# A change to a kernel

A Trainium2 kernel in raw Bass. Each change is traced through the code before it is run; then its result is given, and at the end why.

## The inputs

From the reference program:

~~~python
kernel_name = 'mk_lm_tower_d1_tok_ids1024_r4_413bc0'
~~~

The reference program's inputs, by name, type and shape:

~~~text
x: int32 [8, 512]
L0_tok_embed_table: float32 [500, 256]
L0_tok_conv_w: float32 [256, 1, 31]
L0_tok_conv_b: float32 [256]
L0_attn_w_qkv: float32 [256, 3072]
L0_attn_w_out: float32 [1024, 256]
L0_attn_b_out: float32 [256]
L0_ffn_router_w: float32 [8, 256]
L0_ffn_w1: float32 [256, 3072]
L0_ffn_w2: float32 [3072, 256]
~~~

## The kernel

This version passes the check below. Parts that the changes do not touch are left out, as marked.

~~~python
from contextlib import ExitStack
from dataclasses import dataclass
from typing import Callable
import concourse.bass as bass
from concourse import mybir
F32 = mybir.dt.float32
F32R = mybir.dt.float32r
BF16 = mybir.dt.bfloat16
I32 = mybir.dt.int32
U32 = mybir.dt.uint32
ALU = mybir.AluOpType
ACT = mybir.ActivationFunctionType
AX = mybir.AxisListType.X
P = 128
BATCHES, SEQ, DIM = 8, 512, 256
TOKENS = BATCHES * SEQ
# ... lines 17 to 23 left out
CG = P // BLK
# ... lines 25 to 34 left out
VC = -(-VOCAB // P)
PICKED = 14
HOTS = 12
GATHERED = BLK - PICKED
EXPERTS = 8
NARROW_W, MAXW = 256, 512
WIDTHS = [NARROW_W] * 4 + [MAXW] * 4
NARROW = sum(w == NARROW_W for w in WIDTHS)
WIDE = EXPERTS - NARROW
FC = MAXW // P
TOPK = 2
QROWS = TOKENS + P
FILLER_ROW = EXPERTS * QROWS
ROW = DIM + 2
TILES = TOKENS * TOPK // P + EXPERTS - 1
AHEAD = 2
SLOTS = 8
# ... lines 52 to 57 stand in the diff
class Programs:
    sync: Callable
    gpsimd: Callable
    scalar: Callable
    vector: Callable
    tensor: Callable
    queued: object = None
    stored: object = None
class Batch:
    def __init__(self, n, par, half):
        self.n, self.par, self.half = n, par, half
    def nth(self, per, k):
        return self.n * per + k
    def is_first(self, count):
        return self.n < count
class Dispatch:
    def __init__(self, sbuf, sem):
        self.filler = sbuf("filler", [P, ROW])
        self.filler_at = sbuf("filler_at", [P, FILLERS, 2], I32)
        self.count = sbuf("count", [P, EXPERTS])
        self.count_i = sbuf("count_i", [P, EXPERTS], I32)
        self.tiles = sbuf("tiles", [P, EXPERTS])
        self.upto = sbuf("upto", [P, EXPERTS, EXPERTS])
        self.end = sbuf("end", [P, EXPERTS])
        self.end_i = sbuf("end_i", [P, EXPERTS], I32)
# ... lines 83 to 88 stand in the diff
def wait_apart(engine, sem, value, passed):
    engine.wait_ge(sem, value)
    engine.sem_inc(passed, 1)
def unless_none(fn):
    def part(b, *args):
        if b is not None:
            fn(b, *args)
    return part
def head_at(a, r):
    return 4 * (a // 2) + 2 * r + a % 2
def on_all(vector):
    return vector.partition_broadcast(P)
def tower(nc, x, embeddings, conv_w, conv_b, w_qkv, w_out, b_out, router_w, w1, w2, out):
    top = ExitStack()
    with top:
        bank = [top.enter_context(nc.psum_tensor(f"bank{i}", [P, 512], F32)) for i in range(8)]
        def sem(name):
            return top.enter_context(nc.semaphore(name))
        def sbuf(stack, name, shape, dt=F32):
            return stack.enter_context(nc.sbuf_tensor(name, shape, dt))
# ... lines 109 to 112 left out
        base = sbuf(top, "base", [P, EXPERTS])
        base0 = sbuf(top, "base0", [P, EXPERTS])
        store = sbuf(top, "store", [P, 3, TOTAL_W])
        table = Dispatch(lambda *args: sbuf(top, *args), sem)
        w1_first = sbuf(top, "w1_first", [P, 2, EXPERTS * MAXW], F32R)
        wqk_hi, wqk_lo = (w1_first[:, n].rearrange("p (k n) -> p k n", k=KC) for n in range(2))
        with ExitStack() as early:
            second_half = sbuf(early, "second_half", [P, 2 * EXPERTS * MAXW])[:]
        w1_second = sbuf(top, "w1_second", [P, 2, EXPERTS * MAXW], F32R)
        w1_parts = (w1_first, w1_second)
        w1_hi_ready, w1_lo_ready, w1_zero = (sem(n) for n in ("w1_hi_ready", "w1_lo_ready", "w1_zero"))
# ... lines 124 to 126 left out
        with ExitStack() as attn_ctx:
# ... lines 128 to 135 left out
            with ExitStack() as ctx:
                attending = attend(nc, ctx, sem, bank, ident, base, base0, rw_t, w1, w2, h_d, store, h_in, loaded, h_stored, raw_in,
                       table, queue_d, out, second_half, wqk_hi, wqk_lo, wv_t, wo, bo_all,
                       w1_parts, w1_hi_ready, w1_lo_ready, w1_zero)
        with ExitStack() as ctx:
            expert_work = experts(nc, ctx, sem, bank, ident, store, raw_in, table, queue_d, out, w1_parts, w1_lo_ready,
                                  w1_zero, attending.queued, attending.stored)
# ... lines 143 to 163 left out
def convolve(nc, ctx, sem, bank, ident, x, embeddings, conv_w, conv_b, w_qkv, w_out, b_out,
             taps_d, store, h_in, loaded, router_w, rw_t, w1_first, second_half, wqk_hi, wqk_lo, wv_t, wo, bo_all):
    def sbuf(name, shape, dt=F32):
        return ctx.enter_context(nc.sbuf_tensor(name, shape, dt))
    ids = sbuf("ids", [P, BLK], I32)
    rows = second_half.rearrange("p (i c) -> p i c", c=DIM)
# ... lines 170 to 183 left out
    words = store[:].rearrange("p a n -> p (a n)")[:, 0:VC * DIM].rearrange("p (k c) -> p k c", k=VC)
# ... lines 185 to 212 left out
    def by_rows(src, dst):
        parts = [(src[:, 0:INNER], dst[:, 0:INNER])]
        for r in range(2):
            parts.append((src[:, INNER:].rearrange("p (j r x d) -> p r j x d", r=2, x=2, d=DH)[:, r],
                          dst[:, INNER:].rearrange("p (j x r d) -> p r j x d", r=2, x=2, d=DH)[:, r]))
        return parts
    with nc.Block() as block:
# ... lines 220 to 250 left out
        def _(pool):
            nc.gpsimd.memset(ident[:], 0.0).then_inc(ident_zero, 1)
            pool.wait_ge(ident_zero, 1)
            nc.gpsimd.affine_select(out=ident[:], in_=ident[:], compare_op=ALU.not_equal, fill=1.0, base=0,
                                    pattern=[[-1, P]], channel_multiplier=1).then_inc(ident_ready, 1)
            nc.gpsimd.iota(word_no[:], [[P, VC]], base=0, channel_multiplier=1,
                           allow_small_or_imprecise_dtypes=True).then_inc(word_no_ready, 1)
            pool.wait_ge(ids_in, 16)
            for i in range(GATHERED):
                pool.indirect_dma_start(out=rows[:, BLK - 1 - i, :], out_offset=None, in_=embeddings,
# ... lines 261 to 268 left out
        def _(act):
            whole = VOCAB // P
            act.dma_start(words[:, 0:whole], embeddings[0:whole * P].rearrange("(k p) c -> p k c", p=P)
                          ).then_inc(words_in, 16)
            act.wait_ge(words_zero, 1)
            act.dma_start(words[0:VOCAB - whole * P, whole], embeddings[whole * P:VOCAB]).then_inc(words_in, 16)
            act.wait_ge(zeros_ready, 1)
            nc.scalar.activation(touched[:], zeros[:], ACT.Copy)
            def make_banded(q, first=0, upto=CG):
                if first == 0:
# ... lines 279 to 281 left out
                for c in range(first, upto):
# ... lines 283 to 286 left out
            def take_picked(pair):
                act.wait_ge(picked_psum, pair + 1)
                at = PICKED - 2 - 2 * pair
                nc.scalar.activation(rows[:, at:at + 2, :], bank[pair][:].rearrange("p (n c) -> p n c", n=2),
                                     ACT.Copy).then_inc(picked, 1)
            act.wait_ge(words_in, 32)
            for n in range(2):
                nc.scalar.activation(words_hi[:, 2 * n:2 * n + 2], words[:, 2 * n:2 * n + 2], ACT.Copy
# ... lines 295 to 315 left out
        def _(dve):
            nc.vector.memset(words[:, VC - 1], 0.0).then_inc(words_zero, 1)
# ... lines 318 to 323 left out
            nc.vector.tensor_reduce(same_ch[:], ident[:].rearrange("p (i c) -> p c i", c=CG), AX, ALU.add
                                    ).then_inc(masks_ready, 1)
            nc.vector.tensor_reduce(tail_rows[:], ident[:, P - CG * PAD:P], AX, ALU.add).then_inc(masks_ready, 1)
            nc.vector.tensor_reduce(head_rows[:], ident[:, 0:P - CG * PAD], AX, ALU.add).then_inc(masks_ready, 1)
# ... lines 328 to 336 left out
            def split_words(n):
                dve.wait_ge(words_hi_ready, n + 1)
                k = slice(2 * n, 2 * n + 2)
                nc.vector.tensor_tensor(words_lo[:, k], words[:, k], words_hi[:, k].bitcast(F32), ALU.subtract
                                        ).then_inc(words_lo_ready, 1)
            def take_turned(s):
                dve.wait_ge(rows_turned, s + 1)
                src = bank[s % 4][:].rearrange("p (g s b) -> p g s b", g=4, s=NBLK)
                dst = turned[:, s % 4]
                nc.vector.tensor_copy(dst[:, :, 1:NBLK], src[:, :, 1:NBLK])
                nc.vector.tensor_scalar(dst[:, :, 0], src[:, :, 0], head_rows[:, 0:1], None, ALU.mult)
                nc.vector.tensor_scalar(dst[:, :, NBLK], src[:, :, 0], tail_rows[:, 0:1], None, ALU.mult
                                        ).then_inc(turned_ready, 1)
            def add_bias(s):
# ... lines 351 to 354 left out
                dst = h[:].rearrange("p o (c g) -> p g c o", c=CG)[:, 4 * s:4 * s + 4]
                bias = cb_all[:].rearrange("p (c g) -> p g c", c=CG)[:, 4 * s:4 * s + 4].unsqueeze(3
                    ).to_broadcast([P, 4, CG, BLK])
                nc.vector.tensor_tensor(dst, src, bias, ALU.add).then_inc(conv_added, 1)
# ... lines 359 to 382 left out
        def _(pe):
            def turn(s):
# ... lines 385 to 388 left out
                for g in range(4):
                    last = nc.tensor.transpose(bank[s % 4][:, P * g:P * g + P],
                                               rows.rearrange("p i (c g) -> p g (i c)", c=CG)[:, 4 * s + g],
# ... lines 392 to 414 left out
            def pick(n):
                pe.wait_ge(hot_ready, n + 1)
                upper = DIM * (1 - n % 2)
                for part, words_part in enumerate((words_hi, words_lo)):
                    if n == 0:
                        pe.wait_ge(words_lo_ready if part else words_hi_ready, 2)
                    for k in range(VC):
                        last = nc.tensor.matmul(bank[n // 2][:, upper:upper + DIM], hot[:, n % HOTS, k],
                                                words_part[:, k], start=(part == 0 and k == 0),
                                                stop=(part == 1 and k == VC - 1))
# ... lines 425 to 452 left out
                conv(s)
def raw_piece(weights, n):
    w1, w2 = weights
    if n < KC:
        return w1.rearrange("(k p) n -> k p n", p=P)[n]
    return w2.rearrange("(h c p) n -> h p c n", p=P, h=2)[n - KC]
def raw_place(store, n):
    return store[:, n % 3] if n < KC else store[:, n % 3].rearrange("p (c n) -> p c n", n=DIM)
def stored_h(store, b):
    return store[b::BATCHES].rearrange("p a n -> p (a n)")[:, 0:BLK * DIM]
def store_h(sp, h_d, store, b):
    return sp.dma_start(h_d.rearrange("(b s o) c -> s b (o c)", b=BATCHES, o=BLK)[:, b], stored_h(store, b))
def piece(store, n, dst):
# ... lines 466 to 480 stand in the diff
    def sbuf(name, shape, dt=F32):
        return ctx.enter_context(nc.sbuf_tensor(name, shape, dt))
    res = sbuf("res", [P, 2, TT, DIM])
    xn = sbuf("xn", [P, TT, DIM])
    xt_hi = sbuf("xt_hi", [P, 2, KC, SEQ], F32R)
    xt_lo = sbuf("xt_lo", [P, 2, KC, SEQ], F32R)
    q = second_half.rearrange("p (b t n) -> p b t n", b=2, t=TT)
    q_max = sbuf("q_max", [P, 2, 8])
    q_sum = sbuf("q_sum", [P, 2, 8])
    q_inv = sbuf("q_inv", [P, 2, 2 * TT, 8])
    k_negmax = sbuf("k_negmax", [P, PAIRS])
    k_exps = sbuf("k_exps", [P, 2, SEQ])
    k_sum = sbuf("k_sum", [P, 2, PAIRS])
# ... lines 494 to 522 left out
    before = sbuf("before", [P, P], BF16)
    every = sbuf("every", [P, P], BF16)
    expert_no = sbuf("expert_no", [P, EXPERTS])
    token_no = sbuf("token_no", [P, TT])
    stored = [sem(f"stored{i}") for i in range(2)]
    consts_pool = sem("consts_pool")
# ... lines 529 to 544 left out
    QK_USES, Q_UNITS, TAIL_USES = 2 + 2 * TT + PAIRS, 2 * TT, 12
# ... lines 546 to 552 left out
    def steps(engine, step):
        batches = [Batch(n, n % 2, n // 2) for n in range(BATCHES)]
        def at(n):
            return batches[n] if 0 <= n < BATCHES else None
        for n in range(-1, BATCHES + 2):
            step(at(n), at(n - 1), at(n + 1), at(n - 2))
    def sync(sp):
        @unless_none
        def load(b):
# ... lines 562 to 574 left out
            if b.is_first(3) and b.n == 2:
# ... lines 576 to 582 left out
                sp.dma_start(queue_d[FILLER_ROW:, :].bitcast(I32).rearrange("(k p) n -> p k n", p=P)[:, :, DIM:],
# ... lines 584 to 586 left out
            sp.wait_ge(res_added, b.nth(2, 2))
            sp.dma_start(out[b.n * SEQ:b.n * SEQ + SEQ, :].rearrange("(p t) c -> p t c", t=TT), res[:, b.par]
                         ).then_inc(stored[b.par], 16)
        def step(b, prev, nxt, old):
            load(nxt)
            store_h2(prev)
        steps(sp, step)
        sp.wait_ge(w1_lo_ready, 1)
        sp.dma_start(raw_place(store, 3), raw_piece((w1, w2), 3)).then_inc(raw_in[3], 16)
        sp.wait_ge(table.ends_ready, 1)
        for e in range(EXPERTS):
            at = sp.value_load(table.end_i[0:1, e:e + 1], min_val=0, max_val=FILLER_ROW)
            sp.dma_start(queue_d[bass.ds(at, P), :], table.filler[:]).then_inc(table.filled, 16)
    def gpsimd(pool):
# ... lines 601 to 610 stand in the diff
                       allow_small_or_imprecise_dtypes=True).then_inc(consts_pool, 1)
        nc.gpsimd.iota(token_no[:], [[1, TT]], base=0, channel_multiplier=TT,
                       allow_small_or_imprecise_dtypes=True).then_inc(consts_pool, 1)
        nc.gpsimd.memset(table.filler[:], 0.0).then_inc(table.consts, 1)
        nc.gpsimd.memset(table.upto[:], 1.0).then_inc(table.consts, 1)
        nc.gpsimd.iota(table.tile_no[:], [[1, TABLE]], base=0, channel_multiplier=0,
                       allow_small_or_imprecise_dtypes=True).then_inc(table.consts, 1)
        pool.wait_ge(table.consts, 3)
        nc.gpsimd.affine_select(out=table.upto[:], in_=table.upto[:], compare_op=ALU.is_ge, fill=0.0, base=0,
                                pattern=[[1, EXPERTS], [-1, EXPERTS]], channel_multiplier=0
                                ).then_inc(table.consts, 1)
        nc.gpsimd.iota(table.filler[:].bitcast(I32)[:, DIM + 1:ROW], [[1, 1]], base=TOKENS, channel_multiplier=1
                       ).then_inc(table.filler_ready, 1)
        nc.gpsimd.memset(table.filler_at[:, :, 0], 0).then_inc(table.filler_ready, 1)
        nc.gpsimd.iota(table.filler_at[:, :, 1], [[P, FILLERS]], base=0, channel_multiplier=1
                       ).then_inc(table.filler_ready, 1)
        pool.wait_ge(consts_pool, 8)
        nc.gpsimd.affine_select(out=before[:], in_=before[:], compare_op=ALU.is_gt, fill=0.0, base=0,
                                pattern=[[1, P]], channel_multiplier=-1).then_inc(consts_pool, 1)
        @unless_none
        def residual(b):
# ... lines 632 to 637 left out
            nc.gpsimd.tensor_tensor(res[:, b.par], h_in[:, b.par],
                                    bo_all[:].unsqueeze(1).to_broadcast([P, TT, DIM]), ALU.add
                                    ).then_inc(res_ready, 1)
        def root(b, mv, ve, r, ready, mid, done):
            wait_apart(pool, ready, b.nth(1, 1), pool_passed)
            nc.gpsimd.tensor_scalar(ve[:], mv[:, :, 1], EPS, None, ALU.add).then_inc(mid, 1)
            pool.wait_ge(mid, b.nth(1, 1))
            nc.gpsimd.tensor_tensor(r[:], ve[:], minus_half[:], ALU.pow).then_inc(done, 1)
# ... lines 646 to 652 left out
        def q_norm(b, u):
            pool.wait_ge(q_inv_ready, b.nth(Q_UNITS, u + 1))
            v = q[:, b.par, u // 2, 512 * (u % 2):512 * (u % 2) + 512].rearrange("p (h d) -> p h d", d=DH)
            nc.gpsimd.tensor_tensor(v, v, q_inv[:, b.par, u].unsqueeze(2).to_broadcast([P, 8, DH]), ALU.mult
                                    ).then_inc(q_ready, 1)
        @unless_none
        def enqueue(b):
            wait_apart(pool, slots_ready, b.nth(1, 1), pool_passed)
            for c in range(TOPK):
                for t in range(TT):
                    pool.indirect_dma_start(
                        out=queue_d, in_=row[:, t, c, :], in_offset=None,
                        out_offset=bass.IndirectOffsetOnAxis(ap=slot[:, TT * c + t:TT * c + t + 1], axis=0)
                    ).then_inc(queued, 16)
        @unless_none
        def w1_pads(last):
            pool.wait_ge(qk_psum, BATCHES * QK_USES)
# ... lines 670 to 678 stand in the diff
                w1_pads(prev)
            q_norm(b, 0)
            q_norm(b, 1)
            q_norm(b, 2)
            q_norm(b, 3)
            q_norm(b, 4)
            q_norm(b, 5)
            q_norm(b, 6)
            q_norm(b, 7)
            root1(nxt)
            root2(prev)
            residual(nxt)
        steps(pool, step)
    def scalar(act):
        def copy(dst, src, waits, done):
            for s, v in waits:
                act.wait_ge(s, v)
            nc.scalar.activation(dst, src, ACT.Copy).then_inc(done, 1)
        @unless_none
        def xt_high(b, kk):
            copy(xt_hi[:, b.par, kk], qk_bank(kk)[:], [(qk_psum, b.nth(QK_USES, kk + 1))], xt_hi_ready)
# ... lines 700 to 724 left out
        def x2_take(b, kk):
            copy(x2_t[:, kk], tail_bank(9 + kk)[:], [(tail_psum, b.nth(TAIL_USES, 10 + kk))], x2t_ready)
# ... lines 727 to 735 left out
        def w1_high(last, kk):
            act.wait_ge(raw_in[kk], 16)
            act.wait_ge(qk_psum, BATCHES * QK_USES)
            act.wait_ge(tail_psum, last.nth(TAIL_USES, 2))
            for src, dst in piece(store, kk, w1_parts[kk][:, 0]):
                done = nc.scalar.activation(dst, src, ACT.Copy)
            done.then_inc(w1_hi_ready, 1)
        def step(b, prev, nxt, old):
# ... lines 744 to 781 left out
        steps(act, step)
    def vector(dve):
        dve.wait_ge(consts_pool, 9)
# ... lines 785 to 800 left out
        def ln_apply(b):
# ... lines 802 to 804 left out
            for t in range(TT):
                last = nc.vector.tensor_scalar(xn[:, t], h_in[:, b.par, t], mean_var[:, t, 0:1], rstd[:, t:t + 1],
                                               ALU.subtract, ALU.mult)
            last.then_inc(xn_ready, 1)
        @unless_none
        def xt_low(b, kk):
            dve.wait_ge(xt_hi_ready, b.nth(KC, kk + 1))
            nc.vector.tensor_tensor(xt_lo[:, b.par, kk], qk_bank(kk)[:], xt_hi[:, b.par, kk].bitcast(F32),
# ... lines 813 to 823 left out
        def q_total(b, u):
            dve.wait_ge(q_exp_ready, b.nth(Q_UNITS, u + 1))
            v = q[:, b.par, u // 2, 512 * (u % 2):512 * (u % 2) + 512].rearrange("p (h d) -> p h d", d=DH)
            link(nc.vector.tensor_reduce(q_sum[:, u % 2], v, AX, ALU.add), q_chain, b, Q_LINKS,
# ... lines 828 to 837 left out
        def context_take(b, n):
# ... lines 839 to 842 left out
            nc.vector.tensor_tensor(context[:, 4 * n:4 * n + 4],
                                    tail_bank(n)[:, 0:4 * DH].rearrange("p (a d) -> p a d", a=4),
                                    k_inv[:, 4 * n:4 * n + 4].unsqueeze(2).to_broadcast([P, 4, DH]), ALU.mult
# ... lines 846 to 852 left out
        def add_attention(b):
            dve.wait_ge(res_ready, b.nth(1, 1))
            for n in range(2):
                dve.wait_ge(tail_psum, b.nth(TAIL_USES, 8 + n))
                r = res[:, b.par, 2 * n:2 * n + 2]
                nc.vector.tensor_tensor(r, tail_bank(7 + n)[:].rearrange("p (t c) -> p t c", t=2), r, ALU.add
# ... lines 859 to 869 left out
        def ln2_apply(b):
# ... lines 871 to 873 left out
            for t in range(TT):
                last = nc.vector.tensor_scalar(row[:, t, :, 0:DIM],
                                               res[:, b.par, t].unsqueeze(1).to_broadcast([P, TOPK, DIM]),
                                               mean_var2[:, t, 0:1], rstd2[:, t:t + 1], ALU.subtract, ALU.mult)
            last.then_inc(row_ready, 1)
        @unless_none
        def route_best(b):
# ... lines 881 to 885 left out
            then(nc.vector.tensor_scalar(prob[:], prob[:], 1.0, None, ALU.add))
# ... lines 887 to 895 left out
            then(nc.vector.tensor_tensor(
                which[:], expert_no[:].unsqueeze(1).to_broadcast(full),
                best_atf[:].rearrange("p c t -> p (c t)").unsqueeze(2).to_broadcast(full), ALU.is_equal))
            nc.vector.tensor_tensor(counted[:].rearrange("p (t e) -> p t e", t=TT), which[:, 0:TT],
                                    which[:, TT:2 * TT], ALU.add).then_inc(counted_ready, 1)
            assert n[0] == BEST_LINKS, n[0]
        @unless_none
        def route_slots(b):
# ... lines 904 to 909 left out
            then(nc.vector.tensor_tensor(place[:], rank[:, 0:TT], base[:].unsqueeze(1).to_broadcast(
                [P, TT, EXPERTS]), ALU.add))
            then(nc.vector.tensor_tensor(base[:], rank[:, TT], base[:], ALU.add))
            then(nc.vector.tensor_tensor(top_sum[:], best[:, :, 0], best[:, :, 1], ALU.add))
            then(nc.vector.tensor_scalar(top_sum[:], top_sum[:], 1e-20, None, ALU.add))
            then(nc.vector.reciprocal(top_sum[:], top_sum[:]))
            nc.vector.tensor_tensor(row[:, :, :, DIM], best[:, :, 0:TOPK],
                                    top_sum[:].unsqueeze(2).to_broadcast([P, TT, TOPK]), ALU.mult)
            then(nc.vector.tensor_copy(row[:].bitcast(I32)[:, :, :, DIM + 1],
                                       token_no[:].unsqueeze(2).to_broadcast([P, TT, TOPK])))
            then(nc.vector.tensor_scalar(token_no[:], token_no[:], float(SEQ), None, ALU.add))
            for c in range(TOPK):
                last = nc.vector.tensor_tensor(placed[:, TT * c:TT * c + TT], which[:, TT * c:TT * c + TT],
                                               place[:], ALU.mult)
            then(last)
            then(nc.vector.tensor_reduce(slotf[:], placed[:], AX, ALU.add))
# ... lines 926 to 928 left out
        def w1_low(last, kk):
            dve.wait_ge(w1_hi_ready, kk + 1)
            hi, lo = (piece(store, kk, w1_parts[kk][:, part]) for part in range(2))
            for (src, high), (_, dst) in zip(hi, lo):
                done = nc.vector.tensor_tensor(dst, src, high.bitcast(F32), ALU.subtract)
            done.then_inc(w1_lo_ready, 1)
        def step(b, prev, nxt, old):
# ... lines 936 to 966 left out
            if b is None:
                w1_low(prev, 1)
            k_max(b, 4)
            k_max(b, 5)
            ln_apply(nxt)
            k_max(b, 6)
            k_max(b, 7)
            xt_low(nxt, 0)
            xt_low(nxt, 1)
        steps(dve, step)
        n = [0]
        def chained(ins):
            n[0] += 1
# ... lines 980 to 988 stand in the diff
        word2, word4 = taken(1, TABLE // 2), taken(1, TABLE // 4)
        chained(nc.vector.tensor_copy(table.end_i[:], base[:]))
        chained(nc.vector.tensor_tensor(table.count[:], base[:], base0[:], ALU.subtract))
        chained(nc.vector.tensor_scalar(table.count[:], table.count[:], float(P - 1), None, ALU.add))
        chained(nc.vector.tensor_copy(table.count_i[:], table.count[:]))
        nc.vector.tensor_scalar(table.count_i[:], table.count_i[:], 7, None, ALU.logical_shift_right
                                ).then_inc(table.ends_ready, 1)
        dve.wait_ge(table.ends_ready, 1)
        chained(nc.vector.tensor_copy(table.tiles[:], table.count_i[:]))
        dve.wait_ge(table.consts, 4)
        chained(nc.vector.tensor_tensor(upto_tiles, table.upto[:], table.tiles[:].unsqueeze(1).to_broadcast(
            [P, EXPERTS, EXPERTS]), ALU.mult))
        chained(nc.vector.tensor_reduce(table.end[:], upto_tiles, AX, ALU.add))
        full = [1, TABLE, EXPERTS]
        chained(nc.vector.tensor_tensor(passed, table.end[0:1].unsqueeze(1).to_broadcast(full),
                                     table.tile_no[:].unsqueeze(2).to_broadcast(full), ALU.is_le))
        chained(nc.vector.tensor_reduce(expert_f, passed, AX, ALU.add))
        chained(nc.vector.tensor_tensor(passed, passed, table.tiles[0:1].unsqueeze(1).to_broadcast(full),
                                        ALU.mult))
        chained(nc.vector.tensor_reduce(start_f, passed, AX, ALU.add))
        chained(nc.vector.tensor_tensor(start_f, table.tile_no[:], start_f, ALU.subtract))
        chained(nc.vector.tensor_scalar(start_f, start_f, float(P), None, ALU.mult))
        chained(nc.vector.scalar_tensor_tensor(out=start_f, in0=expert_f, scalar=float(QROWS), in1=start_f,
                                            op0=ALU.mult, op1=ALU.add))
        chained(nc.vector.tensor_copy(table.row_of[:], start_f))
# ... lines 1014 to 1020 stand in the diff
        pairs = word2.rearrange("p (n u) -> p n u", u=2)
        chained(nc.vector.scalar_tensor_tensor(out=word4, in0=pairs[:, :, 1], scalar=float(EXPERTS ** 2),
                                               in1=pairs[:, :, 0], op0=ALU.mult, op1=ALU.add))
        pairs = word4.rearrange("p (n u) -> p n u", u=2)
        nc.vector.scalar_tensor_tensor(out=table.word_of[:], in0=pairs[:, :, 1], scalar=float(EXPERTS ** 4),
                                       in1=pairs[:, :, 0], op0=ALU.mult, op1=ALU.add).then_inc(table.ready, 1)
    def tensor(pe):
        pe.wait_ge(consts_pool, 9)
        def first(b):
            return b.is_first(1)
        def qk_free(b, use):
            prev = use - 3
            if prev < 0:
                if first(b):
# ... lines 1035 to 1042 left out
        TAIL_READS = [(ctx_ready, 2, 1), (ctx_ready, 2, 2), (g_ready, 4, 1), (g_ready, 4, 2),
# ... lines 1044 to 1046 left out
        def tail_free(b, use):
            prev = use - 3
            if prev < 0 and first(b):
                return
            done, per, n = TAIL_READS[prev % TAIL_USES]
            pe.wait_ge(done, b.nth(per, n if prev >= 0 else n - per))
        @unless_none
        def xt(b, kk):
            pe.wait_ge(xn_ready, b.nth(1, 1))
            qk_free(b, kk)
            for t in range(TT):
                last = nc.tensor.transpose(qk_bank(kk)[:, P * t:P * t + P], xn[:, t, P * kk:P * kk + P], ident[:])
            last.then_inc(qk_psum, 1)
        def split_product(o, pairs):
            n = 0
            for lh, ll, rh, rl in pairs:
                for a, c in ((lh, rh), (lh, rl), (ll, rh)):
                    n += 1
                    last = nc.tensor.matmul(o, a, c, start=(n == 1), stop=(n == 3 * len(pairs)))
            return last
        @unless_none
        def q_unit(b, u):
# ... lines 1069 to 1073 left out
            split_product(qk_bank(2 + u)[:], [
                (xt_hi[:, b.par, kk, t:t + P], xt_lo[:, b.par, kk, t:t + P],
                 wqk_hi[:, kk, c:c + 512], wqk_lo[:, kk, c:c + 512]) for kk in range(KC)]
            ).then_inc(qk_psum, 1)
        @unless_none
        def k_unit(b, c):
            qk_free(b, 10 + c)
            w = slice(INNER + P * c, INNER + P * c + P)
            split_product(qk_bank(10 + c)[:], [
                (wqk_hi[:, kk, w], wqk_lo[:, kk, w], xt_hi[:, b.par, kk], xt_lo[:, b.par, kk])
                for kk in range(KC)]).then_inc(qk_psum, 1)
        @unless_none
        def k_turn(b, c):
            pe.wait_ge(k_exp_ready, b.nth(PAIRS, c + 1))
            if c >= 2 or not first(b):
# ... lines 1089 to 1123 left out
        def m_of(b):
            pe.wait_ge(g_ready, b.nth(4, 4))
            tail_free(b, 6)
            for kk in range(KC):
                for a in range(PAIRS):
                    last = nc.tensor.matmul(tail_bank(6)[:, DIM * kk:DIM * kk + DIM],
                                            wv_t[:, a, P * kk:P * kk + P], g[:, a],
# ... lines 1131 to 1133 left out
        def attention_of(b):
            pe.wait_ge(m_hi_ready, b.nth(1, 1))
            pe.wait_ge(m_lo_ready, b.nth(1, 1))
            for n in range(2):
                tail_free(b, 7 + n)
                for a in range(2):
                    t = P * (2 * n + a)
                    last = split_product(tail_bank(7 + n)[:, DIM * a:DIM * a + DIM], [
                        (xt_hi[:, b.par, kk, t:t + P], xt_lo[:, b.par, kk, t:t + P], m_hi[:, kk], m_lo[:, kk])
                        for kk in range(KC)])
                last.then_inc(tail_psum, 1)
        @unless_none
        def x2_turn(b):
            pe.wait_ge(row_ready, b.nth(1, 1))
            for kk in range(KC):
                tail_free(b, 9 + kk)
                for t in range(TT):
                    last = nc.tensor.transpose(tail_bank(9 + kk)[:, P * t:P * t + P],
                                               row[:, t, 0, P * kk:P * kk + P], ident[:])
                last.then_inc(tail_psum, 1)
        @unless_none
        def router(b):
            pe.wait_ge(x2t_ready, b.nth(KC, KC))
            tail_free(b, 11)
            for kk in range(KC):
                for t in range(TT):
                    last = nc.tensor.matmul(tail_bank(11)[COLS * t:COLS * t + COLS, 2 * P:3 * P], rw_t[:, kk],
                                            x2_t[:, kk, P * t:P * t + P], start=(kk == 0), stop=(kk == KC - 1),
# ... lines 1162 to 1177 left out
        def step(b, prev, nxt, old):
# ... lines 1179 to 1214 left out
        steps(pe, step)
    return Programs(sync, gpsimd, scalar, vector, tensor, queued, stored)
def experts(nc, ctx, sem, bank, ident, store, raw_in, table, queue_d, out, w1_parts, w1_lo_ready, w1_zero, queued, stored):
    def sbuf(name, shape, dt=F32):
        return ctx.enter_context(nc.sbuf_tensor(name, shape, dt))
    w2_hi = sbuf("w2_hi", [P, EXPERTS * FC, DIM], F32R)
    w2_lo = sbuf("w2_lo", [P, EXPERTS * FC, DIM], F32R)
    rows = sbuf("queue_rows", [P, SLOTS, ROW])
    x_hi = sbuf("x_hi", [P, 2, DIM], F32R)
    x_lo = sbuf("x_lo", [P, 2, DIM], F32R)
    relu = sbuf("relu", [P, 2, MAXW])
    act_w = sbuf("act_w", [P, 2, MAXW])
    a_hi = sbuf("a_hi", [P, 2, MAXW], F32R)
    a_lo = sbuf("a_lo", [P, 2, MAXW], F32R)
    y = sbuf("y", [P, RING, DIM])
    token_at = sbuf("token_at", [P, SLOTS], U32)
    rows_in = [sem(f"rows_in{i}") for i in range(SLOTS)]
    pads_zero = sem("pads_zero")
    w2_hi_ready, w2_lo_ready, x_turned, x_hi_ready, x_lo_ready, up_done, relu_ready, act_ready = (sem(n) for n in (
        "w2_hi_ready", "w2_lo_ready", "x_turned", "x_hi_ready", "x_lo_ready", "up_done", "relu_ready", "act_ready"))
    act_turned, a_hi_ready, a_lo_ready, down_done, y_ready, may_add = (sem(n) for n in (
        "act_turned", "a_hi_ready", "a_lo_ready", "down_done", "y_ready", "may_add"))
    row_used, sp_passed = (sem(n) for n in ("row_used", "sp_passed"))
    added = [sem(f"added{i}") for i in range(RING)]
    def adds_before(turn, u):
        return turn * (SLOTS // RING) + u // RING
    def attention_left(engine):
        for s in stored:
            engine.wait_ge(s, 16 * BATCHES // 2)
# ... lines 1244 to 1257 stand in the diff
                for j in range(first, first + TURN):
                    step(words, j // SLOTS, j % SLOTS, NARROW_W)
    def sync(sp):
        sp.wait_ge(table.ready, 1)
        sp.wait_ge(table.filled, 16 * (EXPERTS + 3))
        attention_left(sp)
        def row_at(j):
            return sp.value_load(table.row_of[0:1, j:j + 1], min_val=0, max_val=FILLER_ROW + (FILLERS - 1) * P)
        def load(j, at):
            if j >= SLOTS:
                sp.wait_ge(row_used, j - SLOTS + 1)
            sp.dma_start(rows[:, j % SLOTS], queue_d[bass.ds(at, P), :]).then_inc(rows_in[j % SLOTS], 16)
        def allow(j):
            sp.wait_ge(y_ready, j + 1)
            if j >= RING:
                differs16 = sp.value_load(table.apart[0:1, j:j + 1], min_val=0, max_val=16)
            for before in range(max(0, j - RING + 1), j):
                if before < RING:
                    sp.wait_ge(added[before % RING], 16)
                else:
                    wait_apart(sp, added[before % RING], differs16 + 16 * (before // RING), sp_passed)
            sp.sem_inc(may_add, 1)
        first_rows = [row_at(j) for j in range(SLOTS)]
        sp.wait_ge(queued, 16 * TOPK * TT * BATCHES)
        for j in range(SLOTS):
            load(j, first_rows[j])
        for j in range(TILES):
            if j + SLOTS < TILES:
                load(j + SLOTS, row_at(j + SLOTS))
            allow(j)
# ... lines 1288 to 1295 stand in the diff
            pool.indirect_dma_start(
                out=out, in_=y[:, j % RING, :], in_offset=None, compute_op=ALU.add,
                out_offset=bass.IndirectOffsetOnAxis(ap=token_at[:, j % SLOTS:j % SLOTS + 1], axis=0)
            ).then_inc(added[j % RING], 16)
        for r, s in enumerate(added):
            pool.wait_ge(s, 16 * len(range(r, TILES, RING)))
    def scalar(act):
        def w2_high(n):
            act.wait_ge(raw_in[n], 16)
            for src, dst in piece(store, n, w2_hi):
                last = nc.scalar.activation(dst, src, ACT.Copy)
            last.then_inc(w2_hi_ready, 1)
        def x_high(j, u):
            need(act, x_turned, j + 1)
            need(act, up_done, j - 1)
# ... lines 1311 to 1316 left out
        def act_high(j, u, width):
            need(act, act_turned, j + 1)
            need(act, down_done, j - 1)
            nc.scalar.activation(a_hi[:, u % 2, 0:width], bank[4 + u % 2][:, 0:width], ACT.Copy
                                 ).then_inc(a_hi_ready, 1)
        def take_y(turn, u):
            need(act, down_done, turn * SLOTS + u + 1)
            need(act, added[u % RING], adds_before(turn, u) * 16)
            nc.scalar.activation(y[:, u % RING], bank[6 + u % 2][:, 0:DIM], ACT.Copy).then_inc(y_ready, 1)
        def step(words, turn, u, width):
            j = turn * SLOTS + u
            if j < TILES:
                take_relu(j, u, width)
            if j + AHEAD < TILES:
                x_high(j + AHEAD, u)
            if 1 <= j <= TILES:
                act_high(j - 1, u + 1, width)
            if 2 <= j <= TILES + 1:
                take_y(turn, u - 2)
        attention_left(act)
        w2_high(2)
        w2_high(3)
        x_high(0, 0)
        x_high(1, 1)
        act.wait_ge(table.ready, 1)
        all_turns(act, step)
    def vector(dve):
        def w2_low(n):
            dve.wait_ge(w2_hi_ready, n - 1)
            for (src, hi), (_, dst) in zip(piece(store, n, w2_hi), piece(store, n, w2_lo)):
                last = nc.vector.tensor_tensor(dst, src, hi.bitcast(F32), ALU.subtract)
            last.then_inc(w2_lo_ready, 1)
        def x_low(j, u):
            need(dve, x_hi_ready, j + 1)
            nc.vector.tensor_tensor(x_lo[:, u % 2], bank[u % 2][:, 0:DIM], x_hi[:, u % 2].bitcast(F32),
                                    ALU.subtract).then_inc(x_lo_ready, 1)
        def take_token(turn, u):
            need(dve, added[u % RING], adds_before(turn - 1, u + RING) * 16)
            nc.vector.tensor_copy(token_at[:, u:u + 1], rows[:, u, DIM + 1:ROW].bitcast(U32)
                                  ).then_inc(row_used, 1)
        def square(j, u, width):
            need(dve, relu_ready, j + 1)
            need(dve, act_turned, j - 1)
            nc.vector.scalar_tensor_tensor(out=act_w[:, u % 2, 0:width], in0=relu[:, u % 2, 0:width],
                                           scalar=rows[:, u, DIM:DIM + 1], in1=relu[:, u % 2, 0:width],
                                           op0=ALU.mult, op1=ALU.mult).then_inc(act_ready, 1)
        def act_low(j, u, width):
            need(dve, a_hi_ready, j + 1)
            nc.vector.tensor_tensor(a_lo[:, u % 2, 0:width], bank[4 + u % 2][:, 0:width],
                                    a_hi[:, u % 2, 0:width].bitcast(F32), ALU.subtract).then_inc(a_lo_ready, 1)
        def step(words, turn, u, width):
            j = turn * SLOTS + u
            if j < TILES:
                square(j, u, width)
                take_token(turn, u)
            if j + AHEAD < TILES:
                x_low(j + AHEAD, u)
            if 1 <= j <= TILES:
                act_low(j - 1, u + 1, width)
        attention_left(dve)
        w2_low(2)
        w2_low(3)
        x_low(0, 0)
        x_low(1, 1)
        dve.wait_ge(table.ready, 1)
        all_turns(dve, step)
    def tensor(pe):
        def x_turn(j, u, slot, turn):
            need(pe, rows_in[slot], (turn + 1) * 16)
            need(pe, x_lo_ready, j - 1)
            for k in range(KC):
                last = nc.tensor.transpose(bank[u % 2][:, P * k:P * k + P], rows[:, slot, P * k:P * k + P],
                                           ident[:])
            last.then_inc(x_turned, 1)
        def split_product(o, pairs, parts):
            n = 0
            for lh, ll, rh, rl in pairs:
                for a, c in ((lh, rh), (lh, rl), (ll, rh)):
                    n += 1
                    last = nc.tensor.matmul(o, a, c, start=(n == 1), stop=(n == parts))
            return last
        def up(j, u, e, width):
            need(pe, x_lo_ready, j + 1)
            need(pe, act_ready, j - 1)
            w = bass.ds(e * MAXW, width)
            split_product(bank[2 + u % 2][:, 0:width], [
                (x_hi[:, u % 2, P * k:P * k + P], x_lo[:, u % 2, P * k:P * k + P], w1_parts[k][:, 0, w],
                 w1_parts[k][:, 1, w])
                for k in range(KC)], 3 * KC).then_inc(up_done, 1)
        def act_turn(j, u, width):
            need(pe, act_ready, j + 1)
            need(pe, a_lo_ready, j - 1)
            for f in range(width // P):
                last = nc.tensor.transpose(bank[4 + u % 2][:, P * f:P * f + P], act_w[:, u % 2, P * f:P * f + P],
                                           ident[:])
            last.then_inc(act_turned, 1)
        def down(j, u, e, width):
# ... lines 1414 to 1416 left out
            hi, lo = (w[:].rearrange("p c n -> p (c n)") for w in (w2_hi, w2_lo))
            at = [bass.ds(e * (FC * DIM) + f * DIM, DIM) for f in range(chunks)]
            split_product(bank[6 + u % 2][:, 0:DIM], [
                (a_hi[:, u % 2, P * f:P * f + P], a_lo[:, u % 2, P * f:P * f + P], hi[:, at[f]], lo[:, at[f]])
                for f in range(chunks)], 3 * chunks).then_inc(down_done, 1)
        def expert_at(words, j):
            return (words[j // SLOTS] >> (3 * (j % SLOTS))) & (EXPERTS - 1)
        def step(words, turn, u, width):
            j = turn * SLOTS + u
            if j < TILES:
                up(j, u, expert_at(words, j), width)
            if j + AHEAD < TILES:
                x_turn(j + AHEAD, u, (u + AHEAD) % SLOTS, turn + (u + AHEAD) // SLOTS)
            if 1 <= j <= TILES:
                act_turn(j - 1, u + 1, width)
            if j == 2:
                pe.wait_ge(w2_lo_ready, 2)
                pe.wait_ge(pads_zero, 2)
            if 2 <= j <= TILES + 1:
                down(j - 2, u, expert_at(words, j - 2), width)
        x_turn(0, 0, 0, 0)
        x_turn(1, 1, 1, 0)
# ... lines 1439 to 1445 stand in the diff
def kernel(**inputs):
    import numpy as np
    import concourse.bacc as bacc
    from concourse.bass_utils import run_bass_kernel_spmd
    nc = bacc.Bacc("TRN2", target_bir_lowering=False, num_devices=1)
    arrays, args = {}, []
    for name in _INS:
        a = np.ascontiguousarray(inputs[name])
        if name == "x":
            a = np.concatenate([a[:, SEQ - PAD:], a[:, :SEQ - PAD]], axis=1)
            a = np.ascontiguousarray(a.reshape(BATCHES, NBLK, BLK).transpose(1, 0, 2).reshape(P, BLK))
        arrays[f"in_{name}"] = a
        args.append(nc.dram_tensor(f"in_{name}", a.shape, mybir.dt.from_np(a.dtype), kind="ExternalInput").ap())
    out = nc.dram_tensor("out", (TOKENS + P, DIM), F32, kind="ExternalOutput").ap()
# ... lines 1460 to 1462 left out
~~~

## The check

Each version is built for the chip and then run in the instruction-level simulator with its race detector on. The run must end, and the outputs must be finite and agree with the reference within bounds. A version can fail by a data race, a semaphore race, a deadlock, NaN or inf, wrong values, a read of memory that it has not written, or a refusal by the build. The simulator fills memory that was never written with NaN and refuses most reads of bytes that still belong to an earlier tile.

## Change 1, to the kernel above

~~~diff
--- before.py
+++ after.py
@@ -52,6 +52,8 @@
 TABLE = -(-TILES // SLOTS) * SLOTS
 FILLERS = TABLE - TOKENS * TOPK // P
 TURN = 2
+TURNS = -(-(TILES + AHEAD) // TURN)
+TURN_WORDS = -(-TURNS // SLOTS)
 RING = 4
 TOTAL_W = sum(WIDTHS)
 @dataclass
@@ -83,6 +85,7 @@
         self.tile_no = sbuf("tile_no", [1, TABLE])
         self.row_of = sbuf("row_of", [1, TABLE], I32)
         self.word_of = sbuf("word_of", [1, TABLE // SLOTS], I32)
+        self.kind_of = sbuf("kind_of", [1, TURN_WORDS], I32)
         self.apart = sbuf("apart", [1, TABLE], I32)
         self.consts, self.filler_ready, self.ends_ready, self.filled, self.chain, self.ready = (sem(n) for n in (
             "table_consts", "filler_ready", "ends_ready", "filled", "table_chain", "table_ready"))
@@ -466,15 +469,15 @@
     r = store[:, n % 3]
     if n < KC:
         own = NARROW * NARROW_W
-        return [(r[:, 0:own].rearrange("p (e w) -> p e w", w=NARROW_W),
-                 dst[:, WIDE * MAXW:].rearrange("p (e w) -> p e w", w=MAXW)[:, :, 0:NARROW_W]),
-                (r[:, own:], dst[:, 0:WIDE * MAXW])]
+        dst = dst.rearrange("p (h e w) -> p h e w", h=2, w=MAXW)
+        return [(r[:, 0:own].rearrange("p (h e w) -> p h e w", h=2, w=NARROW_W), dst[:, :, 0:2, 0:NARROW_W]),
+                (r[:, own:].rearrange("p (h e w) -> p h e w", h=2, w=MAXW), dst[:, :, 2:4])]
     r = r.rearrange("p (c n) -> p c n", n=DIM)
     if n == KC:
-        return [(r[:, 0:8].rearrange("p (e c) n -> p e (c n)", c=2),
-                 dst[:, WIDE * FC:].rearrange("p (e c) n -> p e (c n)", c=FC)[:, :, 0:2 * DIM]),
-                (r[:, 8:12], dst[:, 0:4])]
-    return [(r, dst[:, 4:WIDE * FC])]
+        return [(r[:, 0:8].rearrange("p (h e c) n -> p h e (c n)", h=2, c=2),
+                 dst[:].rearrange("p (h e c) n -> p h e (c n)", h=2, c=FC)[:, :, 0:2, 0:2 * DIM]),
+                (r[:, 8:12], dst[:, 2 * FC:3 * FC])]
+    return [(r[:, 0:4], dst[:, 3 * FC:4 * FC]), (r[:, 4:12], dst[:, 6 * FC:8 * FC])]
 def attend(nc, ctx, sem, bank, ident, base, base0, rw_t, w1, w2, h_d, store, h_in, loaded, h_stored, raw_in,
            table, queue_d, out, second_half, wqk_hi, wqk_lo, wv_t, wo, bo_all,
            w1_parts, w1_hi_ready, w1_lo_ready, w1_zero):
@@ -601,10 +604,10 @@
         nc.gpsimd.memset(minus_half[:], -0.5).then_inc(consts_pool, 1)
         nc.gpsimd.memset(before[:], 1.0).then_inc(consts_pool, 1)
         nc.gpsimd.memset(every[:], 1.0).then_inc(consts_pool, 1)
-        nc.gpsimd.iota(expert_no[:, 0:WIDE], [[1, WIDE]], base=NARROW, channel_multiplier=0,
-                       allow_small_or_imprecise_dtypes=True).then_inc(consts_pool, 1)
-        nc.gpsimd.iota(expert_no[:, WIDE:], [[1, NARROW]], base=0, channel_multiplier=0,
-                       allow_small_or_imprecise_dtypes=True).then_inc(consts_pool, 1)
+        by_kind = expert_no[:].rearrange("p (h k e) -> p k h e", h=2, k=2)
+        for kind in range(2):
+            nc.gpsimd.iota(by_kind[:, kind], [[2, 2], [1, 2]], base=NARROW * kind, channel_multiplier=0,
+                           allow_small_or_imprecise_dtypes=True).then_inc(consts_pool, 1)
         nc.gpsimd.iota(base0[:], [[QROWS, EXPERTS]], base=0, channel_multiplier=0,
                        allow_small_or_imprecise_dtypes=True).then_inc(consts_pool, 1)
         nc.gpsimd.iota(base[:], [[QROWS, EXPERTS]], base=0, channel_multiplier=0,
@@ -670,9 +673,8 @@
             pool.wait_ge(tail_psum, last.nth(TAIL_USES, 2))
             for kk in range(KC):
                 for part in range(2):
-                    pad = w1_parts[kk][:, part].bitcast(F32)[:, WIDE * MAXW:]
-                    nc.gpsimd.memset(pad.rearrange("p (e w) -> p e w", w=MAXW)[:, :, NARROW_W:MAXW], 0.0
-                                     ).then_inc(w1_zero, 1)
+                    pad = w1_parts[kk][:, part].bitcast(F32).rearrange("p (h e w) -> p h e w", h=2, w=MAXW)
+                    nc.gpsimd.memset(pad[:, :, 0:2, NARROW_W:MAXW], 0.0).then_inc(w1_zero, 1)
         def step(b, prev, nxt, old):
             enqueue(old)
             if b is None:
@@ -980,9 +982,9 @@
             ins.then_inc(table.chain, 1)
             dve.wait_ge(table.chain, n[0])
         space, at = x2_t[:].rearrange("p k n -> p (k n)"), [0]
-        def taken(rows, n):
+        def taken(rows, n, within=space):
             at[0] += n
-            return space[0:rows, at[0] - n:at[0]]
+            return within[0:rows, at[0] - n:at[0]]
         passed = taken(1, TABLE * EXPERTS).rearrange("p (t e) -> p t e", e=EXPERTS)
         upto_tiles = taken(P, EXPERTS * EXPERTS).rearrange("p (t e) -> p t e", e=EXPERTS)
         expert_f, start_f, differs = (taken(1, TABLE) for _ in range(3))
@@ -1014,7 +1016,29 @@
         chained(nc.vector.memset(differs[:, 0:1], 0.0))
         chained(nc.vector.tensor_tensor(differs[:, 1:], expert_f[:, 1:], expert_f[:, 0:TABLE - 1], ALU.not_equal))
         chained(nc.vector.tensor_scalar(table.apart[:], differs, 16.0, None, ALU.mult))
-        chained(nc.vector.tensor_scalar(expert_f, expert_f, float(EXPERTS - 1), None, ALU.min))
+        chained(nc.vector.tensor_scalar(differs, expert_f, float(EXPERTS) - 0.5, -float(EXPERTS), ALU.is_gt, ALU.mult))
+        chained(nc.vector.tensor_tensor(expert_f, expert_f, differs, ALU.add))
+        done, at[0] = passed.rearrange("p t e -> p (t e)"), 0
+        wide_i, wide = taken(1, TABLE, done).bitcast(I32), taken(1, TABLE, done)
+        in_pair, in_turn = taken(1, TABLE // TURN, done), taken(1, TURN_WORDS * SLOTS, done)
+        turns2, turns4 = (taken(1, TURN_WORDS * SLOTS // m, done) for m in (2, 4))
+        chained(nc.vector.tensor_copy(wide_i, expert_f))
+        chained(nc.vector.tensor_scalar(wide_i, wide_i, 1, 1, ALU.logical_shift_right, ALU.bitwise_and))
+        chained(nc.vector.tensor_copy(wide, wide_i))
+        pairs = wide.rearrange("p (n u) -> p n u", u=TURN)
+        nc.vector.memset(in_turn, 0.0)
+        chained(nc.vector.tensor_tensor(in_pair, pairs[:, :, 0], pairs[:, :, 1], ALU.max))
+        chained(nc.vector.tensor_copy(in_turn[:, 1:TABLE // TURN + 1], in_pair))
+        chained(nc.vector.tensor_tensor(in_turn[:, 0:TABLE // TURN], in_turn[:, 0:TABLE // TURN], in_pair, ALU.max))
+        pairs = in_turn.rearrange("p (n u) -> p n u", u=2)
+        chained(nc.vector.scalar_tensor_tensor(out=turns2, in0=pairs[:, :, 1], scalar=2.0, in1=pairs[:, :, 0],
+                                               op0=ALU.mult, op1=ALU.add))
+        pairs = turns2.rearrange("p (n u) -> p n u", u=2)
+        chained(nc.vector.scalar_tensor_tensor(out=turns4, in0=pairs[:, :, 1], scalar=4.0, in1=pairs[:, :, 0],
+                                               op0=ALU.mult, op1=ALU.add))
+        pairs = turns4.rearrange("p (n u) -> p n u", u=2)
+        chained(nc.vector.scalar_tensor_tensor(out=table.kind_of[:], in0=pairs[:, :, 1], scalar=16.0,
+                                               in1=pairs[:, :, 0], op0=ALU.mult, op1=ALU.add))
         pairs = expert_f.rearrange("p (n u) -> p n u", u=2)
         chained(nc.vector.scalar_tensor_tensor(out=word2, in0=pairs[:, :, 1], scalar=float(EXPERTS),
                                                in1=pairs[:, :, 0], op0=ALU.mult, op1=ALU.add))
@@ -1244,14 +1268,17 @@
     def need(engine, s, value):
         if value > 0:
             engine.wait_ge(s, value)
-    def all_turns(engine, step):
-        words = []
-        for first in range(0, TILES + AHEAD, TURN):
-            if first % SLOTS == 0 and first < TILES:
+    def all_turns(engine, step, by_expert=False):
+        words, kinds = [], []
+        for n in range(TURNS):
+            first = n * TURN
+            if n % SLOTS == 0:
+                kinds.append(engine.value_load(table.kind_of[0:1, n // SLOTS:n // SLOTS + 1], min_val=0,
+                                               max_val=2 ** SLOTS - 1))
+            if by_expert and first % SLOTS == 0 and first < TILES:
                 words.append(engine.value_load(table.word_of[0:1, first // SLOTS:first // SLOTS + 1], min_val=0,
                                                max_val=EXPERTS ** SLOTS - 1))
-            oldest = max(first - AHEAD, 0)
-            with engine.If(((words[oldest // SLOTS] >> (3 * (oldest % SLOTS))) & (EXPERTS - 1)) < WIDE):
+            with engine.If(((kinds[-1] >> (n % SLOTS)) & 1) > 0):
                 for j in range(first, first + TURN):
                     step(words, j // SLOTS, j % SLOTS, MAXW)
             with engine.Else():
@@ -1288,8 +1315,8 @@
     def gpsimd(pool):
         attention_left(pool)
         for w in (w2_hi, w2_lo):
-            pad = w[:].bitcast(F32)[:, WIDE * FC:].rearrange("p (e c) n -> p e (c n)", c=FC)
-            nc.gpsimd.memset(pad[:, :, 2 * DIM:], 0.0).then_inc(pads_zero, 1)
+            pad = w[:].bitcast(F32).rearrange("p (h e c) n -> p h e (c n)", h=2, c=FC)
+            nc.gpsimd.memset(pad[:, :, 0:2, 2 * DIM:], 0.0).then_inc(pads_zero, 1)
         pool.wait_ge(table.ready, 1)
         for j in range(TILES):
             pool.wait_ge(may_add, j + 1)
@@ -1439,7 +1466,7 @@
         pe.wait_ge(table.ready, 1)
         pe.wait_ge(w1_lo_ready, KC)
         pe.wait_ge(w1_zero, 2 * KC)
-        all_turns(pe, step)
+        all_turns(pe, step, by_expert=True)
     return Programs(sync, gpsimd, scalar, vector, tensor)
 _INS = ['x', 'L0_tok_embed_table', 'L0_tok_conv_w', 'L0_tok_conv_b', 'L0_attn_w_qkv', 'L0_attn_w_out',
         'L0_attn_b_out', 'L0_ffn_router_w', 'L0_ffn_w1', 'L0_ffn_w2']
~~~

### Trace

1. The hunks, in order.
- Constants: `TURNS`, `TURN_WORDS`.
- `Dispatch`: new `kind_of`, [1, TURN_WORDS] I32.
- `piece`: new destination places for w1 (n = 0, 1) and w2 (n = 2, 3).
- `attend` gpsimd: two iotas into `expert_no`.
- `w1_pads`: the memset pattern.
- `taken`: gains `within`.
- Table arithmetic: filler experts map to 0 instead of 7, and a new chain makes `kind_of` inside the old `passed` bytes.
- `all_turns`: the branch now tests a `kind_of` bit, and words are loaded only with `by_expert`.
- `experts` gpsimd: w2 pad pattern.
- `tensor`: `by_expert=True`.

2. Constants. TILES = 8192/128 + 7 = 71, TABLE = 72, TURNS = ceil(73/2) = 37, TURN_WORDS = ceil(37/8) = 5. `kind_of` adds 20 bytes per partition before padding, so no space sum is needed.

3. Expert order. `by_kind` views the 8 columns as (h, k, e) = (2, 2, 2). Kind 0 writes 2h + e to positions 0, 1, 4, 5, giving experts 0, 1, 2, 3. Kind 1 writes 4 + 2h + e to positions 2, 3, 6, 7, giving experts 4 to 7. `expert_no` is therefore [0,1,4,5,2,3,6,7], and bit 1 of a position means wide. There are still two increments, so `consts_pool` still reaches 8 before the select and 9 after it.

4. Does `piece` agree with that order? For w1 the narrow source is [P,2,2,256] and goes to `dst[:, :, 0:2, 0:NARROW_W]`, positions 0, 1, 4, 5. The wide source [P,2,2,512] goes to `2:4`, positions 2, 3, 6, 7. For w2 at n = 2, chunks 0..7 are the four narrow experts, and chunks 8..11 are expert 4, placed at 8:12 (position 2). At n = 3, `r[:, 0:4]` is expert 5 at 12:16, and `r[:, 4:12]` is experts 6 and 7 at 24:32. All agree. The operands have three free dimensions at most. The Trainium skill's scalar-operand page gives the two-tensor layout as three 3-D patterns, and the passing `add_bias` uses three free dimensions.

5. Pads. w1 pads cover columns 256..511 of positions 0, 1, 4, 5, with 2*KC = 4 increments. w2 pads cover `2 * DIM:` of the same positions, with 2 increments. PE waits `w1_zero` 4 and `pads_zero` 2. The pad bytes are disjoint from those `piece` writes, so no conflict arises.

6. Scratch. `passed` has 72*8 = 576 floats. The new pieces take 72 + 72 + 36 + 40 + 20 + 10 = 250. The last reader of `passed`, the reduction into `start_f`, was chained earlier. `word2` and `word4` were taken before the counter was reset. Does the unchained `memset(in_turn, 0.0)` race with the copy into `in_turn[:, 1:37]`? The chained max after it is waited on before the copy, and the VectorE queue is strict FIFO. The next instruction touches only `wide` and `in_pair`, so the memset has its intervening instruction and its later wait. This closes.

7. Values. `is_gt 7.5` times -8 turns expert 8 into 0 and leaves 0..7 alone. `apart` and `row_of` were made before that. `(wide_i >> 1) & 1` is the width bit. The copy and in-place max give `in_turn[k] = max(pair[k-1], pair[k])`, with `in_turn[0] = pair[0]` and `in_turn[36] = pair[35]`. The folds 40 → 20 → 10 → 5 with weights 2, 4, 16 place turn n at bit n % 8 of word n // 8. That matches `(kinds[-1] >> (n % SLOTS)) & 1`. The last write is chained before `table.ready` is incremented, and every engine waits `table.ready` before `all_turns`.

8. Loads. Kind words load at n = 0, 8, 16, 24, 32: five loads for five words. PE word loads fall at first = 0, 8, ..., 64: nine. `expert_at` is asked for tiles up to 70, word 8. At n = 36, first = 72 performs only `down(70)`, and its kind is pair 35. All engines test the same bits, so semaphore counts match across engines.

9. Which columns exist when a turn is wide? Turn n runs `up`, `take_relu`, `square` for tiles 2n and 2n+1, act stages for 2n-1 and 2n, and `down` for 2n-2 and 2n-1. All use turn n's width. The bit covers every tile whose own expert is wide, so no wide tile is cut short. The open question is a narrow tile whose early stages ran in a narrow turn and whose late stages run in a wide turn.

10. Before the change, positions 0..3 were wide and sorted first, and the branch tested the oldest tile. With wide tiles first, widths went 512 then 256 and never rose. Now positions 0, 1 are narrow and come first, and positions 2, 3 are wide. With 8192 picks over 8 experts, a typical expert has about 8 tiles, so the example rise is at tile 16, turn 8. Exact counts depend on the inputs.

11. The rise by hand, pairs 0..7 narrow and pair 8 wide. Turns 0..7 have bit 0 and width 256; turn 8 has bit 1.
- Turn 7, j = 14: `square` writes `act_w[:, 0, 0:256]`.
- Turn 7, j = 15: `square` writes `act_w[:, 1, 0:256]`; `act_high(14)` and `act_low(14)` write `a_hi[:, 0, 0:256]` and `a_lo[:, 0, 0:256]`.
- Turn 8, j = 16: `act_turn(15)` has width 512, so `for f in range(width // P)` transposes f = 2, 3, which is `act_w[:, 1, 256:512]`.
- The same step issues `down(14)` with the wide width. Its `chunks` line is left out. If it follows width, it reads `a_hi[:, 0, 256:512]` and `a_lo[:, 0, 256:512]`.

12. Who wrote `act_w[:, 1, 256:512]` by then? The only printed writer is `square`, whose output is `act_w[:, u % 2, 0:width]`. With width 256 in every odd step up to 15, it never touched these bytes. `square(17)`, the first at width 512 in half 1, waits `act_turned` of 16 tiles, so it follows `act_turn(15)`. The `experts` gpsimd program memsets only the w2 pads. The omitted `take_relu` lines feed `relu`, which `square` reads, and there is no sign there of a fill of `act_w`.

13. Do the zero pads make this harmless? The w2 pads are zero for narrow positions, so finite leftovers would multiply to 0. That holds for a later rise, such as position 3 to 4 to 6, where both halves have been written at 512. It does not hold for the first rise. `act_w` belongs to `experts` and is allocated after the attention context closed, so columns 256..511 hold either another tensor's bytes or the NaN fill. The check refuses most reads of the first, and NaN times a zero pad stays NaN in the second.

14. Can the first rise be absent? Only if no tile were wide at all, or if tile 0 or 1 were already wide, the latter meaning positions 0 and 1 fill at most one tile between them. Routing 4096 tokens makes that implausible. A fall is safe because the max with the previous pair holds 512 for one more turn.

15. Weighing. Weight placement, the table chain, bit packing, counters and branch agreement all close. The one fault is at the first narrow-to-wide turn, on every schedule: `act_turn` reads the upper half of `act_w` before any write under that name. A read of unwritten or foreign bytes is met first; NaN reaching the output would come afterwards. The remaining doubt is whether finite leftovers from attention are tolerated, in which case the zero pads would hide them. The forecast is a refused read.

Verdict before the run: it reads memory that it has not written, or goes out of bounds (chance of passing: 24 in 100).

### Result

The version read memory that it had not written, or went out of bounds.

~~~text
RuntimeError: Attempt to read data for sbuf tensor a_hi (id: 96) accessed memory that's potentially conflicting with
  - m_hi (line 485, 
~~~

## Trying a fix

Step 11 found this: at the first rise `down(14)` at width 512 reads `a_hi[:, 0, 256:512]`, written only to 256. The cut message names that `a_hi` (id 96) and `m_hi` (line 485) beneath it. `a_lo` and `act_w` share the slip, so all three get filled upper halves.

~~~diff
--- before.py
+++ after.py
@@ -1407,4 +1407,9 @@
         x_low(1, 1)
         dve.wait_ge(table.ready, 1)
+        need(dve, relu_ready, 1)
+        nc.vector.memset(act_w[:, :, NARROW_W:MAXW], 0.0).then_inc(pads_zero, 1)
+        for part in (a_hi, a_lo):
+            nc.vector.memset(part[:, :, NARROW_W:MAXW].bitcast(F32), 0.0).then_inc(pads_zero, 1)
+        dve.wait_ge(pads_zero, 5)
         all_turns(dve, step)
     def tensor(pe):
@@ -1459,5 +1464,5 @@
             if j == 2:
                 pe.wait_ge(w2_lo_ready, 2)
-                pe.wait_ge(pads_zero, 2)
+                pe.wait_ge(pads_zero, 5)
             if 2 <= j <= TILES + 1:
                 down(j - 2, u, expert_at(words, j - 2), width)
~~~

Zeros fill every upper half before `square(0)`. Its `act_ready` orders PE's reads, and through `act_turned` the scalar writes, after them. Waiting for `relu_ready` 1, which `square(0)` awaits anyway, keeps the memsets behind the attention phase and the `queued` DMAs. `pads_zero` now totals 2 + 3 = 5 and no semaphore or tensor is added. The remaining risks are another fault that the refusal hid and the left-out lines. Chance of passing: 86 in 100.

The patched version passed the check.

The run confirms that zeroed upper halves of `act_w`, `a_hi` and `a_lo` cure the refused read; the patched version was not run on a chip. No run tested one memset alone. At the first rise the late stages read unfilled upper columns only in half 1 of `act_w` and half 0 of `a_hi` and `a_lo`. That `relu_ready` keeps the memsets behind `queued` rests on left-out `take_relu` lines. The vector engine's turns now start only after the w2 pads, because the memsets share `pads_zero` with them; the fault did not ask for that order.

## Why change 1 failed

The deciding rule is the check's: most reads of bytes that still belong to an earlier tile are refused, the matmul's read of `a_hi` in `down` included, even where zero weights would cancel them. The only printed readers of `a_hi` are `act_low` and `down`. `act_low` takes the same width as the `act_high` of its tile, so the reader is `down`, although its `chunks` line is left out.

The old order put wide experts first and branched on the oldest tile, so the width never rose and no late stage read more columns than its tile's early stages had written.

Harm on a chip is unclear (not run). Finite leftovers times the zero pads vanish, but a NaN or inf pattern would survive.

The trace in hindsight. The forecast was right. Steps 10 and 11 decided it: the width now rises, and the late stages of a narrow tile then run wide. Step 15 is false in its place: it calls the `act_turn` read of the upper half of `act_w` "the one fault", while the refused read was of `a_hi`. Its remark that a refused read is met before any NaN reaches the output holds. By issue order `act_turn(15)` does precede `down(14)`; why its read was not refused is not shown. Step 11's `down` read rested on the left-out `chunks` line, and step 12 on left-out `take_relu` lines. The result settles step 15's doubt about leftovers for `a_hi`: the check refuses that read, zero pads or not. The patched version passed with the new weight placement, table chain and bit tests untouched, as steps 3 to 8 expected. The counts 71, 72, 37, 5, 250 and nine word loads recount correctly.

To carry over. When a change reorders work whose width varies per turn, check whether the width can now rise between pipeline stages, and who wrote the extra columns of each staging buffer before the first wide read; zero weights downstream do not make that read legal for the checker.
